# A change to a kernel

A Trainium2 kernel in raw Bass. Each change is traced through the code before it is run; then its result is given, and at the end why.

## The inputs

The reference program's inputs, by name, type and shape:

~~~text
L0_attn_x: float32 [4, 2048, 512]
L0_attn_input_weights: float32 [512, 512]
L0_attn_xis: float32 [512]
L0_attn_proj_matrix: float32 [512, 512]
L0_ffn_router_w: float32 [512, 64]
L0_ffn_gate_w: float32 [64, 512, 256]
L0_ffn_up_w: float32 [64, 512, 256]
L0_ffn_down_w: float32 [64, 256, 512]
L0_ffn_shared_gate_w: float32 [512, 256]
L0_ffn_shared_up_w: float32 [512, 256]
L0_ffn_shared_down_w: float32 [256, 512]
~~~

## The kernel

This version passes the check below. Parts that the changes do not touch are left out, as marked.

~~~python
from contextlib import ExitStack
import concourse.bass as bass
from concourse import mybir
ALU = mybir.AluOpType
ACT = mybir.ActivationFunctionType
F32 = mybir.dt.float32
F32R = mybir.dt.float32r
BF16 = mybir.dt.bfloat16
I32 = mybir.dt.int32
U32 = mybir.dt.uint32
AX_X = mybir.AxisListType.X
P = 128
H = 512
HB = H // P
TOKENS = 8192
GROUP = 512
J = GROUP // P
GROUPS = TOKENS // GROUP
E = 64
EG = 8
RG = E // EG
TOP_GROUPS = 4
K = 8
CAP = 256
CB = CAP // P
I = 256
IB = I // P
SCALE = 2.5
EPS = 1e-5
RSQRT_SEED = 0x5F3759DF
SLOTS = E * CAP
SPARE = CAP
ROW = H + E
GU = 2 * HB * I
DN = IB * H
OUTSIDE = 2 * SLOTS
SCATTER = 16 * J * K
class Turn:
    def __init__(self, i, b, odd=0):
        self.i, self.b, self.odd = i, b, odd
        self.n = 2 * i + b
        self.q = 2 * odd + b
    def next(self):
        return Turn(self.i, 1, self.odd) if self.b == 0 else Turn(self.i + 1, 0, 1 - self.odd)
    def prev(self):
        return Turn(self.i, 0, self.odd) if self.b == 1 else Turn(self.i - 1, 1, 1 - self.odd)
def turn(n):
    return Turn(n // 2, n % 2, n // 2 % 2)
def four(i, k):
    return Turn(i + k // 2, k % 2, 1 - k // 2)
def at_least(eng, sem, value):
    if not (isinstance(value, int) and value <= 0):
        eng.wait_ge(sem, value)
def build(nc, x, iw, xis, proj, router_w, gate_w, up_w, down_w, sgate_w, sup_w, sdown_w, out):
    with ExitStack() as ctx:
        def sb(name, shape, dt=F32):
            return ctx.enter_context(nc.sbuf_tensor(name, shape, dt))
        def ps(name, shape):
            return ctx.enter_context(nc.psum_tensor(name, shape, F32))
        def sem(name):
            return ctx.enter_context(nc.semaphore(name))
        rows = nc.dram_tensor("rows", [TOKENS + SPARE, ROW], F32).ap()
        slot_token = nc.dram_tensor("slot_token", [SLOTS, 1], F32).ap()
        ident = sb("ident", [P, P])
        fold = sb("fold", [P, E])
        before = sb("before", [P, P], BF16)
# ... lines 67 to 87 left out
        corr_row = sb("corr_row", [3, H], F32R)
        xbuf = [sb(f"xbuf{b}", [P, J, H]) for b in range(2)]
        xn = sb("xn", [P, J, H])
        xt_hi = [sb(f"xt_hi{b}", [P, HB, GROUP], F32R) for b in range(2)]
        xt_lo = [sb(f"xt_lo{b}", [P, HB, GROUP], F32R) for b in range(2)]
        wait_carrier = sb("wait_carrier", [P, 1])
        pool_carrier = sb("pool_carrier", [P, 1])
# ... lines 95 to 142 left out
        square = hid
        iw_raw = raw[1][:, 0:HB * H].rearrange("p (c d) -> p c d", c=HB)
        zeros = outs[0][:].rearrange("p a h -> p (a h)")[:, 0:ROW]
        no_token_i = outs[1][0:E, 0, 0:CAP].bitcast(I32)
        no_token = outs[1][0:E, 1, 0:CAP]
        xe = [xbuf[b][:].rearrange("p j h -> p (j h)")[:, 0:CB * ROW].rearrange("p (c h) -> p c h", c=CB)
              for b in range(2)]
        egu_hi = [proj_hi[:].rearrange("p a b -> p (a b)"), sgu_hi[:, :]]
        egu_lo = [proj_lo[:].rearrange("p a b -> p (a b)"), sgu_lo[:, :]]
        edn_hi = [sdn_hi[:, :], feat_hi[:, 0:IB, :].rearrange("p a b -> p (a b)")]
        edn_lo = [sdn_lo[:, :], feat_lo[:, 0:IB, :].rearrange("p a b -> p (a b)")]
        ptr = ps("ptr", [P, 2, 512])
        pmm2 = ps("pmm", [P, 2, 512])
        pout2 = ps("pout", [P, 2, 512])
        pmm = [pmm2[:, b, :] for b in range(2)]
        pout = [pout2[:, b, :] for b in range(2)]
        plog = ps("plog", [P, 512])
        ppos = ps("ppos", [P, 512])
        ptr_e = ptr[:].rearrange("p a b -> p (a b)").rearrange("p (h c) -> p h c", h=HB)
        ident_made = sem("ident_made")
        consts_made = sem("consts_made")
        ab_made = sem("ab_made")
        iw_norm_made = sem("iw_norm_made")
        iw_norm_turned = sem("iw_norm_turned")
        pool_step = sem("pool_step")
        xis_loaded = sem("xis_loaded")
        proj_loaded = sem("proj_loaded")
        iw_loaded = sem("iw_loaded")
        router_loaded = sem("router_loaded")
        table_made = sem("table_made")
        xis_turned = sem("xis_turned")
        corr3_made = sem("corr3_made")
        corr_turned = sem("corr_turned")
        corr_row_made = sem("corr_row_made")
        ab2_exp = sem("ab2_exp")
        ab2_made = sem("ab2_made")
        router_hi_made = sem("router_hi_made")
        router_made = sem("router_made")
        shared_hi_made = sem("shared_hi_made")
        shared_lo_made = sem("shared_lo_made")
        vec_step = sem("vec_step")
        x_loaded = [sem(f"x_loaded{b}") for b in range(2)]
        moments_made = sem("moments_made")
        xn_made = sem("xn_made")
        norm3_made = sem("norm3_made")
        xn_stored = sem("xn_stored")
        w_made = sem("w_made")
        w_stored = sem("w_stored")
        turned = sem("turned")
        xt_hi_made = sem("xt_hi_made")
        xt_lo_made = sem("xt_lo_made")
        norm_row_made = sem("norm_row_made")
        dot_done = sem("dot_done")
# ... lines 196 to 210 left out
        logits_t_made = sem("logits_t_made")
        expn_made = sem("expn_made")
        chosen_made = sem("chosen_made")
        pos_done = sem("pos_done")
        slots_made = sem("slots_made")
        scattered = [sem(f"scattered{b}") for b in range(2)]
        slot_rows_loaded = sem("slot_rows_loaded")
# ... lines 218 to 246 left out
        def _(sp):
            def load_x(g):
                sp.dma_start(xbuf[g.b][:], x_groups[g.n]).then_inc(x_loaded[g.b], 16)
            def load_gate_up(b, gate, up):
                sp.dma_start(raw[b][:, 0:GU // 2].rearrange("p (c i) -> p c i", c=HB),
                             gate.rearrange("(c p) i -> p c i", p=P)).then_inc(gu_loaded[b], 16)
                sp.dma_start(raw[b][:, GU // 2:GU].rearrange("p (c i) -> p c i", c=HB),
                             up.rearrange("(c p) i -> p c i", p=P)).then_inc(gu_loaded[b], 16)
            def load_down(b, down):
                sp.dma_start(raw[b][:, GU:].rearrange("p (c h) -> p c h", c=IB),
                             down.rearrange("(c p) h -> p c h", p=P)).then_inc(dn_loaded[b], 16)
            def store_xn(g):
                sp.wait_ge(xn_made, g.n + 1)
                sp.dma_start(rows_groups[g.n][:, :, 0:H], xn[:]).then_inc(xn_stored, 16)
            def store_w(g):
                sp.wait_ge(w_made, g.n + 1)
                sp.dma_start(rows_groups[g.n][:, :, H:ROW], weight[:]).then_inc(w_stored, 16)
            def load_residual(g):
                for a in range(2):
                    at_least(sp, out_stored[a], 16 * g.n)
                    sp.dma_start(outs[a][:], x_halves[g.n, a]).then_inc(residual_loaded[a], 16)
            def store_out(g, a):
                sp.wait_ge(out_free, 2 + J * g.n + 2 * a + 2)
                sp.dma_start(out_halves[g.n, a], outs[a][:]).then_inc(out_stored[a], 16)
            def group(g, load=True, last=False):
                load_residual(g)
                if load:
                    load_x(Turn(g.i + 1, g.b))
                if not last:
                    store_xn(g.next())
                store_out(g, 0)
                if not last:
                    store_w(g.next())
                store_out(g, 1)
            sp.dma_start(xis_row[:], xis.rearrange("(c p) -> c p", p=P)).then_inc(xis_loaded, 16)
            sp.dma_start(xbuf[1][:], proj.rearrange("(c p) d -> p c d", p=P)).then_inc(proj_loaded, 16)
            sp.dma_start(iw_raw, iw.rearrange("(c p) d -> p c d", p=P)).then_inc(iw_loaded, 16)
            load_x(turn(0))
            sp.dma_start(router_raw, router_w.rearrange("(c p) e -> p c e", p=P)).then_inc(router_loaded, 16)
            load_gate_up(0, sgate_w, sup_w)
            load_down(0, sdown_w)
            sp.wait_ge(consts_made, 1)
            sp.dma_start(slot_token.rearrange("(e s) o -> e (s o)", s=CAP), no_token).then_inc(table_made, 16)
            for c in range(SPARE // P):
                at = slice(TOKENS + c * P, TOKENS + (c + 1) * P)
                sp.dma_start(rows[at, :], zeros).then_inc(table_made, 16)
                sp.dma_start(out[at, :], zeros[:, 0:H]).then_inc(table_made, 16)
            sp.wait_ge(turned, 2)
            load_x(turn(1))
            sp.wait_ge(iw_norm_turned, 1)
            load_gate_up(1, gate_w[1], up_w[1])
            load_down(1, down_w[1])
            store_xn(turn(0))
            sp.wait_ge(shared_lo_made, 2)
            load_gate_up(0, gate_w[0], up_w[0])
            load_down(0, down_w[0])
            sp.wait_ge(table_made, 16 * (1 + 2 * SPARE // P))
            store_w(turn(0))
            group(turn(0))
            group(turn(1))
            with sp.Fori(1, GROUPS // 2 - 1) as i:
                for b in range(2):
                    group(Turn(i, b))
            group(turn(GROUPS - 2), load=False)
            load_residual(turn(GROUPS - 1))
            for b in range(2):
# ... lines 313 to 317 left out
            def refill(e):
                b = e.b
                sp.wait_ge(egu_hi_made, e.n - 1)
                sp.wait_ge(egu_lo_made, e.n - 1)
                load_gate_up(b, gate_w[e.n], up_w[e.n])
                sp.wait_ge(edn_hi_made, e.n - 1)
                sp.wait_ge(edn_lo_made, e.n - 1)
                load_down(b, down_w[e.n])
# ... lines 326 to 329 left out
        def _(act):
            copy = ACT.Copy
            def features(s, r, hi, scale=None):
                act.wait_ge(dot_done, HB * s + r + 1)
                at_least(act, feat_lo_made, HB * s + r - 1)
                act.activation(feat[:, r % 2], pmm[r % 2], ACT.Exp, scale=ab[:, r:r + 1]).then_inc(exp_done, 1)
                act.wait_ge(exp_done, HB * s + r + 1)
                if scale is None:
                    act.activation(hi[:, r, :], feat[:, r % 2], copy).then_inc(feat_hi_made, 1)
                else:
                    act.activation(hi[:, r, :], feat[:, r % 2], copy, scale=scale).then_inc(feat_hi_made, 1)
            def hidden(g, i):
                act.wait_ge(gate_done, IB * g.n + i + 1)
                at_least(act, hid_made, IB * g.n + i)
                act.activation(gate_t[:], pmm[0], ACT.Tanh, scale=0.5).then_inc(tanh_done, 1)
            def hidden_hi(g, i):
                act.wait_ge(hid_made, IB * g.n + i + 1)
                act.activation(shid_hi[:, i, :], hid[:], copy).then_inc(hid_hi_made, 1)
            def copy_logits(g):
                act.wait_ge(logits_t_done, g.n + 1)
                at_least(act, chosen_made, g.n)
                act.activation(logits_t, plog[:], copy).then_inc(logits_t_made, 1)
            def exp_logits(g):
                act.wait_ge(logits_done, g.n + 1)
                act.activation(expn[:].rearrange("p j e -> p (j e)"), plog[:, 0:J * E], ACT.Exp,
                               scale=-1.0).then_inc(expn_made, 1)
            def hi_half(n, half, dst, psum=ptr):
                act.wait_ge(turned, 2 * n + half + 1)
                act.activation(dst[:, 2 * half:2 * half + 2, :], psum[:], copy).then_inc(xt_hi_made, 1)
            def hi_norm(g):
                act.activation(norm_row[g.b][:], ppos[0:3, :], copy).then_inc(norm_row_made, 1)
            def group(g, last=False):
                nxt = g.next()
                for r in range(HB):
                    features(1 + g.n, r, feat_hi)
                if not last:
                    hi_half(nxt.n + 2, 0, xt_hi[nxt.b])
                hidden(g, 0)
                if not last:
                    hi_half(nxt.n + 2, 1, xt_hi[nxt.b])
                    hi_norm(nxt)
                hidden_hi(g, 0)
                if not last:
                    copy_logits(nxt)
                if not last:
                    exp_logits(nxt)
                hidden(g, 1)
                hidden_hi(g, 1)
            act.wait_ge(ab_made, 1)
            act.activation(ab2[:], ab[:], ACT.Exp, scale=2.0).then_inc(ab2_exp, 1)
            def square_sum(r):
                ins = act.activation(square[:] if r % 2 == 0 else gate_t[:], iw_raw[:, r, :], ACT.Square,
                                     accum_out=iw_norm[:, r:r + 1])
                if r >= 1:
                    ins.then_inc(iw_norm_made, 1)
                    act.wait_ge(iw_norm_made, r)
            hi_half(0, 0, proj_hi, ptr)
            act.wait_ge(iw_loaded, 16)
            square_sum(0)
            hi_half(0, 1, proj_hi, pmm2)
            for half in range(2):
                hi_half(1, half, xt_hi[1], (pout2, ptr)[half])
            for r in range(1, HB):
                square_sum(r)
            act.wait_ge(corr_turned, 1)
            act.activation(corr_row[:], ppos[0:3, :], copy).then_inc(corr_row_made, 1)
            act.wait_ge(iw_norm_turned, 1)
            hi_norm(turn(1))
            act.wait_ge(router_loaded, 16)
            act.activation(router[:, :, 0:E], router_raw, copy).then_inc(router_hi_made, 1)
            act.wait_ge(ab2_made, 1)
            features(0, 0, wt_hi, scale=ab2[:, 0:1])
            act.wait_ge(gu_loaded[0], 32)
            act.activation(sgu_hi[:], raw[0][:, 0:GU], copy).then_inc(shared_hi_made, 1)
            features(0, 1, wt_hi, scale=ab2[:, 1:2])
            features(0, 2, wt_hi, scale=ab2[:, 2:3])
            for half in range(2):
                hi_half(2, half, xt_hi[0], (pout2, ptr)[half])
            hi_norm(turn(0))
            features(0, 3, wt_hi, scale=ab2[:, 3:4])
            copy_logits(turn(0))
            exp_logits(turn(0))
            act.wait_ge(dn_loaded[0], 16)
            act.activation(sdn_hi[:], raw[0][:, GU:], copy).then_inc(shared_hi_made, 1)
            group(turn(0))
            group(turn(1))
# ... lines 416 to 420 left out
            def gate_up_hi(e):
                act.wait_ge(gu_loaded[e.b], 32 * (e.i + (2 if e.b == 0 else 1)))
                act.activation(egu_hi[e.b], raw[e.b][:, 0:GU], copy).then_inc(egu_hi_made, 1)
            def down_hi(e):
                act.wait_ge(dn_loaded[e.b], 16 * (e.i + (2 if e.b == 0 else 1)))
                act.activation(edn_hi[e.b], raw[e.b][:, GU:], copy).then_inc(edn_hi_made, 1)
            def e_turned_hi(e):
                act.wait_ge(e_turned, e.n + 1)
                act.activation(xt_hi[e.b][:, :, 0:CAP], ptr_e, copy).then_inc(e_xt_hi_made, 1)
            def e_silu(e):
                act.wait_ge(e_gate_done, e.n + 1)
                at_least(act, e_hid_made, e.n)
                act.activation(gate_t[:], pmm[0], ACT.Silu).then_inc(silu_done, 1)
            def e_hidden_hi(e):
                act.wait_ge(e_hid_made, e.n + 1)
                act.activation(hid_hi[:, e.b].rearrange("p a b -> p (a b)"), hid[:], copy).then_inc(
                    e_hid_hi_made, 1)
            def e_out(e):
                act.wait_ge(slot_w_made, e.n + 1)
                at_least(act, added, 16 * CB * (e.n - 1))
                for c in range(CB):
                    act.wait_ge(down_done, CB * e.n + c + 1)
                    act.activation(outs[e.b][:, c], pout[c], copy, scale=slot_w[e.q][:, c:c + 1]).then_inc(
                        e_out_made, 1)
            def stage(e, next_rows=True, next_weights=True, out_prev=True):
                if next_rows:
                    e_turned_hi(e.next())
                if next_weights:
                    gate_up_hi(e.next())
                e_silu(e)
                down_hi(e)
                e_hidden_hi(e)
                if out_prev:
                    e_out(e.prev())
# ... lines 455 to 458 left out
            e_turned_hi(turn(0))
            stage(turn(0), next_weights=False, out_prev=False)
            for b in range(2):
                act.wait_ge(out_stored[b], 16 * GROUPS)
# ... lines 463 to 466 left out
            stage(turn(E - 2))
            stage(turn(E - 1), next_rows=False, next_weights=False)
            e_out(turn(E - 1))
        @block.vector
        def _(dve):
            steps = [0]
            def step(ins, base=0, apart=False):
                ins.then_inc(vec_step, 1)
                steps[0] += 1
                dve.wait_ge(vec_step, base + steps[0])
                if apart:
                    dve.memset(wait_carrier[:], 0.0)
            def split_norm(norm, base=0):
                step(dve.tensor_copy(norm_r[:], norm[:]), base)
                dve.tensor_copy(norm3[:, :, 0:2], norm_r[:].bitcast(F32).unsqueeze(2).to_broadcast([P, J, 2]))
                dve.tensor_tensor(norm3[:, :, 2], norm[:], norm_r[:].bitcast(F32), ALU.subtract).then_inc(
                    norm3_made, 1)
            def lo_half(n, half, hi, lo, psum=ptr):
                dve.wait_ge(xt_hi_made, 2 * n + half + 1)
                at = slice(2 * half, 2 * half + 2)
                dve.tensor_tensor(lo[:, at, :], psum[:], hi[:, at, :].bitcast(F32), ALU.subtract).then_inc(
                    xt_lo_made, 1)
            def features_lo(s, r, hi, lo, scale=1.0):
                dve.wait_ge(feat_hi_made, HB * s + r + 1)
                if isinstance(scale, float):
                    ins = dve.tensor_tensor(lo[:, r, :], feat[:, r % 2], hi[:, r, :].bitcast(F32), ALU.subtract)
                else:
                    ins = dve.scalar_tensor_tensor(out=lo[:, r, :], in0=feat[:, r % 2], scalar=scale,
                                                   in1=hi[:, r, :].bitcast(F32), op0=ALU.mult,
                                                   op1=ALU.subtract)
                ins.then_inc(feat_lo_made, 1)
            def moments(g):
                dve.wait_ge(x_loaded[g.b], 16 * (g.i + 1))
                for j in range(J):
                    ins = dve.bn_stats(stats[:, j, :], xbuf[g.b][:, j, :])
                ins.then_inc(moments_made, 1)
            def deviations(g, base):
                dve.wait_ge(moments_made, g.n + 1)
                dve.memset(wait_carrier[:], 0.0)
                for j in range(J):
                    ins = dve.bn_aggr(mean_var[:, j, :], stats[:, j, :])
                step(ins, base)
                step(dve.tensor_scalar(var_eps[:], mean_var[:, :, 1], EPS, None, ALU.add), base)
                step(dve.tensor_scalar(rstd2[:].bitcast(I32), var_eps[:].bitcast(I32), 1, None,
                                       ALU.arith_shift_right), base)
                step(dve.tensor_scalar(rstd[:].bitcast(I32), rstd2[:].bitcast(I32), -1.0,
                                       float(RSQRT_SEED), ALU.mult, ALU.add), base)
                for _ in range(3):
                    step(dve.tensor_tensor(rstd2[:], rstd[:], rstd[:], ALU.mult), base)
                    step(dve.scalar_tensor_tensor(out=rstd2[:], in0=rstd2[:], scalar=-0.5, in1=var_eps[:],
                                                  op0=ALU.mult, op1=ALU.mult), base)
                    step(dve.scalar_tensor_tensor(out=rstd[:], in0=rstd2[:], scalar=1.5, in1=rstd[:],
                                                  op0=ALU.add, op1=ALU.mult), base)
            def normalise(g, base):
                dve.wait_ge(turned, 2 * (g.n + 2))
                at_least(dve, xn_stored, 16 * g.n)
                for j in range(J):
                    ins = dve.tensor_scalar(xn[:, j, :], xbuf[g.b][:, j, :], mean_var[:, j, 0:1],
                                            rstd[:, j:j + 1], ALU.subtract, ALU.mult)
                ins.then_inc(xn_made, 1)
# ... lines 527 to 530 left out
            def scores(g, base):
                dve.wait_ge(expn_made, g.n + 1)
                step(dve.tensor_scalar(expn[:], expn[:], 1.0, None, ALU.add), base)
                step(dve.reciprocal(score[:], expn[:]), base)
            def best_in_group(base):
                step(dve.tensor_reduce(gmax[:], score[:].rearrange("p j (g e) -> p (j g) e", e=EG), AX_X,
                                       ALU.max), base)
            def rank_groups(base):
                other = gmax[:].unsqueeze(2).to_broadcast([P, J, RG, RG])
                own = gmax[:].unsqueeze(3).to_broadcast([P, J, RG, RG])
                dve.tensor_tensor(beats[:, :, :, 0:RG], other, own, ALU.is_gt)
                step(dve.tensor_tensor(beats[:, :, :, RG:], other, own, ALU.is_equal), base)
                step(dve.tensor_tensor(beats[:, :, :, RG:], beats[:, :, :, RG:],
                                       lower[:].unsqueeze(1).to_broadcast([P, J, RG, RG]), ALU.mult), base)
                step(dve.tensor_reduce(rank[:], beats[:].rearrange("p j g o -> p (j g) o"), AX_X, ALU.add), base)
# ... lines 546 to 558 left out
            def weigh(g, base):
                step(dve.tensor_reduce(wsum[:], top[:], AX_X, ALU.add), base)
                step(dve.tensor_scalar(wsum[:], wsum[:], 1e-9, None, ALU.max), base)
                step(dve.reciprocal(wsum[:], wsum[:]), base)
                at_least(dve, w_stored, 16 * g.n)
                step(dve.scalar_tensor_tensor(out=weight[:], in0=taken[:], scalar=0.0, in1=masked[:],
                                              op0=ALU.is_lt, op1=ALU.mult), base)
                dve.scalar_tensor_tensor(out=weight[:], in0=weight[:], scalar=SCALE,
                                         in1=wsum[:].unsqueeze(2).to_broadcast([P, J, E]),
                                         op0=ALU.mult, op1=ALU.mult).then_inc(w_made, 1)
                step(dve.tensor_reduce(nchosen[:], chosen[:].rearrange("p j e -> p e j"), AX_X, ALU.add), base)
            def place(g, base, psum=ppos[:, 0:J * E]):
                pos = psum.rearrange("p (j e) -> p j e", j=J)
                dve.wait_ge(pos_done, g.n + 1)
                dve.tensor_tensor(earlier[1 - g.b][:], earlier[g.b][:], nchosen[:], ALU.add)
                dve.scalar_tensor_tensor(out=masked[:], in0=pos, scalar=float(CAP), in1=chosen[:],
                                         op0=ALU.is_lt, op1=ALU.mult)
                step(dve.tensor_tensor(key[:], expert_base[:].unsqueeze(1).to_broadcast([P, J, E]), pos,
                                       ALU.subtract), base)
                step(dve.tensor_tensor(key[:], key[:], masked[:], ALU.mult), base, apart=True)
                for j in range(J):
                    ins = dve.max(key8[:, j, :], key[:, j, :])
                step(ins, base)
                at_least(dve, scattered[g.b], SCATTER * g.i)
                dve.tensor_scalar(slots[g.b][:], key8[:], -1.0, float(OUTSIDE), ALU.mult, ALU.add).then_inc(
                    slots_made, 1)
            def hidden(g, i, base):
                dve.wait_ge(tanh_done, IB * g.n + i + 1)
                step(dve.scalar_tensor_tensor(out=gate_a[:], in0=gate_t[:], scalar=1.0, in1=pmm[0],
                                              op0=ALU.add, op1=ALU.mult), base)
                dve.wait_ge(up_done, IB * g.n + i + 1)
                at_least(dve, hid_hi_made, IB * g.n + i)
                dve.scalar_tensor_tensor(out=hid[:], in0=gate_a[:], scalar=0.5, in1=pmm[1],
                                         op0=ALU.mult, op1=ALU.mult).then_inc(hid_made, 1)
            def hidden_lo(g, i):
                dve.wait_ge(hid_hi_made, IB * g.n + i + 1)
                dve.tensor_tensor(shid_lo[:, i, :], hid[:], shid_hi[:, i, :].bitcast(F32),
                                  ALU.subtract).then_inc(hid_lo_made, 1)
            def output(g, j):
                dve.wait_ge(out_done, J * g.n + j + 1)
                dve.wait_ge(residual_loaded[j // 2], 16 * (g.n + 1))
                tile = outs[j // 2][:, j % 2, :]
                dve.tensor_tensor(tile, pout[j % 2], tile, ALU.add).then_inc(out_free, 1)
            def group(g, base, before_last=False, last=False):
                nxt = g.next()
                features_lo(1 + g.n, 0, feat_hi, feat_lo)
                if not last:
                    deviations(nxt, base)
                features_lo(1 + g.n, 1, feat_hi, feat_lo)
                if not last:
                    normalise(nxt, base)
                features_lo(1 + g.n, 2, feat_hi, feat_lo)
                features_lo(1 + g.n, 3, feat_hi, feat_lo)
                if not last:
                    lo_half(nxt.n + 2, 0, xt_hi[nxt.b], xt_lo[nxt.b])
                    lo_half(nxt.n + 2, 1, xt_hi[nxt.b], xt_lo[nxt.b])
                hidden(g, 0, base)
                hidden_lo(g, 0)
                outputs(g, base, before_last, last)
            def outputs(g, base, before_last=False, last=False):
                nxt = g.next()
                if not last:
                    scores(nxt, base)
                    best_in_group(base)
                    rank_groups(base)
                hidden(g, 1, base)
                if not last:
                    choose(nxt, base)
                hidden_lo(g, 1)
                if not last:
                    weigh(nxt, base)
                output(g, 0)
                if not last:
                    place(nxt, base)
                output(g, 1)
                if last:
                    gate_up_lo(turn(0))
                    dve.wait_ge(slot_rows_turned, 1)
                    dve.tensor_copy(slot_cols[:], plog[:, 0:P]).then_inc(slot_cols_made, 1)
                elif not before_last:
                    moments(Turn(g.i + 1, g.b))
                output(g, 2)
                if last:
                    gate_up_lo(turn(1))
                output(g, 3)
            def gate_up_lo(e):
                dve.wait_ge(egu_hi_made, e.n + 1)
                dve.tensor_tensor(egu_lo[e.b], raw[e.b][:, 0:GU], egu_hi[e.b].bitcast(F32),
                                  ALU.subtract).then_inc(egu_lo_made, 1)
# ... lines 648 to 652 left out
            step(dve.tensor_copy(corr_r[:], corr[:]))
            dve.tensor_copy(corr3[:, :, 0], corr_r[:].bitcast(F32))
            dve.tensor_copy(corr3[:, :, 2], corr_r[:].bitcast(F32))
            dve.tensor_tensor(corr3[:, :, 1], corr[:], corr_r[:].bitcast(F32), ALU.subtract).then_inc(
                corr3_made, 1)
            dve.wait_ge(ab2_exp, 1)
            dve.tensor_scalar(ab2[:], ab2[:], 1.0 / H, None, ALU.mult).then_inc(ab2_made, 1)
            for half in range(2):
                lo_half(0, half, proj_hi, proj_lo, (ptr, pmm2)[half])
            for half in range(2):
                lo_half(1, half, xt_hi[1], xt_lo[1], (pout2, ptr)[half])
            dve.wait_ge(iw_norm_made, HB - 1)
            split_norm(iw_norm)
            moments(turn(0))
            deviations(turn(0), 0)
            dve.wait_ge(iw_norm_turned, 1)
            normalise(turn(0), 0)
            dve.wait_ge(ab2_made, 1)
            features_lo(0, 0, wt_hi, wt_lo, scale=ab2[:, 0:1])
            features_lo(0, 1, wt_hi, wt_lo, scale=ab2[:, 1:2])
            dve.wait_ge(router_hi_made, 1)
            dve.tensor_tensor(router[:, :, E:], router_raw, router[:, :, 0:E].bitcast(F32),
                              ALU.subtract).then_inc(router_made, 1)
            moments(turn(1))
            features_lo(0, 2, wt_hi, wt_lo, scale=ab2[:, 2:3])
            for half in range(2):
                lo_half(2, half, xt_hi[0], xt_lo[0], (pout2, ptr)[half])
            features_lo(0, 3, wt_hi, wt_lo, scale=ab2[:, 3:4])
            deviations(turn(1), 0)
            dve.wait_ge(consts_made, 1)
            scores(turn(0), 0)
            def first_group(g, base):
                nxt = g.next()
                features_lo(1, 0, feat_hi, feat_lo)
                best_in_group(base)
                rank_groups(base)
                features_lo(1, 1, feat_hi, feat_lo)
                normalise(nxt, base)
                features_lo(1, 2, feat_hi, feat_lo)
                choose(g, base)
                features_lo(1, 3, feat_hi, feat_lo)
                lo_half(nxt.n + 2, 0, xt_hi[nxt.b], xt_lo[nxt.b])
                weigh(g, base)
                place(g, base, plog[:, J * E:])
                lo_half(nxt.n + 2, 1, xt_hi[nxt.b], xt_lo[nxt.b])
                hidden(g, 0, base)
                hidden_lo(g, 0)
                outputs(g, base)
            start, per_group = steps[0], 35
            steps[0] = 0
            first_group(turn(0), start)
            start += steps[0] - per_group
            steps[0] = 0
            group(turn(1), start + per_group)
            with dve.Fori(1, GROUPS // 2 - 1) as i:
                for b in range(2):
                    steps[0] = 0
                    group(Turn(i, b), start + per_group * (2 * i + b))
                    assert steps[0] == per_group, steps
            steps[0] = 0
            group(turn(GROUPS - 2), start + per_group * (GROUPS - 2), before_last=True)
            steps[0] = 0
            group(turn(GROUPS - 1), start + per_group * (GROUPS - 1), last=True)
            def down_lo(e):
                dve.wait_ge(edn_hi_made, e.n + 1)
                dve.tensor_tensor(edn_lo[e.b], raw[e.b][:, GU:], edn_hi[e.b].bitcast(F32),
                                  ALU.subtract).then_inc(edn_lo_made, 1)
            def e_turned_lo(e):
                dve.wait_ge(e_xt_hi_made, e.n + 1)
                dve.tensor_tensor(xt_lo[e.b][:, :, 0:CAP], ptr_e, xt_hi[e.b][:, :, 0:CAP].bitcast(F32),
                                  ALU.subtract).then_inc(e_xt_lo_made, 1)
            def slot_weights(e):
                at_least(dve, e_out_made, CB * (e.n - 3))
                dve.tensor_copy(slot_w[e.q][:].unsqueeze(2), xe[e.b][:, :, bass.ds(H + e.n, 1)]).then_inc(
                    slot_w_made, 1)
            def e_hidden(e):
                dve.wait_ge(silu_done, e.n + 1)
                dve.wait_ge(e_up_done, e.n + 1)
                at_least(dve, e_hid_hi_made, e.n)
                at_least(dve, e_hid_lo_made, e.n)
                dve.tensor_tensor(hid[:], gate_t[:], pmm[1], ALU.mult).then_inc(e_hid_made, 1)
            def e_hidden_lo(e):
                dve.wait_ge(e_hid_hi_made, e.n + 1)
                dve.tensor_tensor(hid_lo[:, e.b].rearrange("p a b -> p (a b)"), hid[:],
                                  hid_hi[:, e.b].rearrange("p a b -> p (a b)").bitcast(F32),
                                  ALU.subtract).then_inc(e_hid_lo_made, 1)
            def stage(e, next_rows=True, next_weights=True):
                if next_rows:
                    e_turned_lo(e.next())
                    slot_weights(e.next())
                if next_weights:
                    gate_up_lo(e.next())
                e_hidden(e)
                down_lo(e)
                e_hidden_lo(e)
            e_turned_lo(turn(0))
            slot_weights(turn(0))
            stage(turn(0), next_weights=False)
            stage(turn(1))
            with dve.Fori(1, E // 2 - 2, 2) as i:
                for k in range(4):
                    stage(four(i, k))
            stage(turn(E - 2))
            stage(turn(E - 1), next_rows=False, next_weights=False)
        @block.tensor
        def _(pe):
            def products(psum, pairs, first=True, final=True):
                for n, (lh, ll, rh, rl) in enumerate(pairs):
                    pe.matmul(psum, lh, rh, start=first and n == 0, stop=False)
                    pe.matmul(psum, lh, rl, start=False, stop=False)
                    ins = pe.matmul(psum, ll, rh, start=False, stop=final and n == len(pairs) - 1)
                return ins
            def turn_half(n, src, half, small=None, psum=ptr, free=None):
                at_least(pe, xt_lo_made, 2 * n + half if free is None else free)
                for h in range(2):
                    for j in range(J):
                        at = (2 * half + h) * P
                        ins = pe.transpose(psum[:, h, j * P:(j + 1) * P], src[:, j, at:at + P], ident[:])
                if small is not None:
                    ins = turn_small(small)
                ins.then_inc(turned, 1)
            def turn_small(small):
                for j in range(J):
                    ins = pe.transpose(ppos[0:3, j * P:(j + 1) * P], small[:, j, :], ident[:])
                return ins
            def dots(s, r, hi, lo, row):
                projected(r, hi, lo)
                less_norm(r, row)
            def projected(r, hi, lo):
                at = slice(r * P, (r + 1) * P)
                products(pmm[r % 2], [(proj_hi[:, d, at], proj_lo[:, d, at], hi[:, d, :], lo[:, d, :])
                                         for d in range(HB)], final=False)
            def less_norm(r, row):
                pe.matmul(pmm[r % 2], corr_row[:, r * P:(r + 1) * P], row[:], start=False,
                          stop=True).then_inc(dot_done, 1)
            def dense_dots(g):
                pe.wait_ge(xt_lo_made, 2 * (g.n + 2) + 2)
                pe.wait_ge(norm_row_made, g.n + 2)
                for r in range(HB):
                    if r < 2:
                        at_least(pe, hid_made, IB * g.n)
                    pe.wait_ge(exp_done, HB * (g.n + 1) + r - 1)
                    dots(1 + g.n, r, xt_hi[g.b], xt_lo[g.b], norm_row[g.b])
            def shared_products(g, i, m, blocks=range(HB)):
                if 0 not in blocks:
                    pass
                elif i == 0:
                    pe.wait_ge(exp_done, HB * (g.n + 2) - 1 + m)
                else:
                    pe.wait_ge(hid_made, IB * g.n + 1)
                final = HB - 1 in blocks
                at = [slice(m * HB * I + h * I + i * P, m * HB * I + h * I + (i + 1) * P) for h in range(HB)]
                ins = products(pmm[m], [(sgu_hi[:, at[h]], sgu_lo[:, at[h]], xt_hi[g.b][:, h, :],
                                         xt_lo[g.b][:, h, :]) for h in blocks],
                               first=0 in blocks, final=final)
                if final:
                    ins.then_inc((gate_done, up_done)[m], 1)
            def logits(g):
                pe.wait_ge(xt_lo_made, 2 * (g.n + 2) + 2)
                at_least(pe, expn_made, g.n)
                for h in range(HB):
                    for part in (xt_hi, xt_lo):
                        ins = pe.matmul(plog[:], router[:, h, :], part[g.b][:, h, :],
                                        start=(h == 0 and part is xt_hi),
                                        stop=(h == HB - 1 and part is xt_lo))
                ins.then_inc(logits_t_done, 1)
            def fold_logits(g):
                pe.wait_ge(logits_t_made, g.n + 1)
                for j in range(J):
                    ins = pe.matmul(plog[:, j * E:(j + 1) * E], logits_t[:, j * P:(j + 1) * P], fold[:],
                                    start=True, stop=True)
                ins.then_inc(logits_done, 1)
            def positions(g, psum=ppos[:, 0:J * E]):
                pe.wait_ge(chosen_made, g.n + 1)
                pe.wait_ge(norm_row_made, g.n + 2)
                at_least(pe, slots_made, g.n)
                pos = psum.rearrange("p (j e) -> p j e", j=J)
                pe.matmul(pos, before[:], chosen[:], start=True, stop=False)
                for k in range(1, J):
                    pe.matmul(pos[:, k:, :], ones[:], chosen[:, 0:J - k, :], start=False, stop=False)
                pe.matmul(pos, ones[:], earlier[g.b][:].unsqueeze(1).to_broadcast([P, J, E]), start=False,
                          stop=True).then_inc(pos_done, 1)
            def attention(g, j):
                at = slice(j * P, (j + 1) * P)
                pe.wait_ge(feat_lo_made, HB * (g.n + 2))
                pe.wait_ge(out_free, J * g.n + j + 1)
                products(pout[j % 2], [(feat_hi[:, r, at], feat_lo[:, r, at], wt_hi[:, r, :], wt_lo[:, r, :])
                                          for r in range(HB)], final=False)
            def shared_down(g, j):
                at = slice(j * P, (j + 1) * P)
                pe.wait_ge(hid_lo_made, IB * (g.n + 1))
                products(pout[j % 2], [(shid_hi[:, i, at], shid_lo[:, i, at], sdn_hi[:, i * H:(i + 1) * H],
                                           sdn_lo[:, i * H:(i + 1) * H]) for i in range(IB)],
                         first=False).then_inc(out_done, 1)
            def output(g, j):
                attention(g, j)
                shared_down(g, j)
            def group(g):
                nxt = g.next()
                first = isinstance(g.n, int) and g.n == 0
                dense_dots(g)
                pe.wait_ge(xn_made, nxt.n + 1)
                pe.wait_ge(norm3_made, nxt.n + 2)
                turn_half(nxt.n + 2, xn, 0)
                if first:
                    pe.wait_ge(shared_lo_made, 1)
                shared_products(g, 0, 0)
                if first:
                    pe.wait_ge(norm_row_made, 2)
                else:
                    pe.wait_ge(slots_made, nxt.n)
                turn_half(nxt.n + 2, xn, 1, norm3)
                if first:
                    pe.wait_ge(expn_made, 1)
                    positions(g, plog[:, J * E:])
                shared_products(g, 0, 1)
                if first:
                    pe.wait_ge(slots_made, 1)
                logits(nxt)
                shared_products(g, 1, 0, (0, 1))
                fold_logits(nxt)
                shared_products(g, 1, 0, (2, 3))
                shared_products(g, 1, 1)
                attention(g, 0)
                attention(g, 1)
                positions(nxt)
                if first:
                    pe.wait_ge(shared_lo_made, 2)
                shared_down(g, 0)
                shared_down(g, 1)
                output(g, 2)
                output(g, 3)
            def last_group(g):
                dense_dots(g)
                for m in range(2):
                    shared_products(g, 0, m)
                attention(g, 0)
                for m in range(2):
                    shared_products(g, 1, m)
                attention(g, 1)
                shared_down(g, 0)
                shared_down(g, 1)
                output(g, 2)
                pe.wait_ge(slot_rows_loaded, 16)
                pe.wait_ge(expn_made, GROUPS)
                pe.transpose(plog[:, 0:P], slot_rows, ident[:]).then_inc(slot_rows_turned, 1)
                output(g, 3)
            pe.wait_ge(ident_made, 1)
            pe.wait_ge(xis_loaded, 16)
            pe.transpose(ppos[:, 0:HB], xis_row[:], ident[0:HB, 0:HB]).then_inc(xis_turned, 1)
            pe.wait_ge(proj_loaded, 16)
            turn_half(0, xbuf[1], 0, free=0)
            turn_half(0, xbuf[1], 1, psum=pmm2, free=0)
            pe.wait_ge(corr3_made, 1)
            for r in range(HB):
                ins = pe.transpose(ppos[0:3, r * P:(r + 1) * P], corr3[:, r, :], ident[:])
            ins.then_inc(corr_turned, 1)
            pe.wait_ge(iw_loaded, 16)
            turn_half(1, iw_raw, 0, psum=pout2, free=0)
            turn_half(1, iw_raw, 1, free=1)
            pe.wait_ge(xt_lo_made, 4)
            projected(0, xt_hi[1], xt_lo[1])
            pe.wait_ge(norm3_made, 1)
            pe.wait_ge(corr_row_made, 1)
            turn_small(norm3).then_inc(iw_norm_turned, 1)
            projected(1, xt_hi[1], xt_lo[1])
            pe.wait_ge(norm_row_made, 1)
            for r in range(2):
                less_norm(r, norm_row[1])
            for r in range(2, HB):
                pe.wait_ge(exp_done, r - 1)
                if r == HB - 1:
                    pe.wait_ge(xn_made, 1)
                    turn_half(2, xn, 0, psum=pout2, free=3)
                    pe.wait_ge(norm3_made, 2)
                    turn_half(2, xn, 1, norm3, free=4)
                dots(0, r, xt_hi[1], xt_lo[1], norm_row[1])
            pe.wait_ge(router_made, 1)
            logits(turn(0))
            pe.wait_ge(consts_made, 1)
            fold_logits(turn(0))
            group(turn(0))
            group(turn(1))
            with pe.Fori(1, GROUPS // 2 - 1) as i:
                for b in range(2):
                    group(Turn(i, b))
            group(turn(GROUPS - 2))
            last_group(turn(GROUPS - 1))
            def e_turn(e):
                pe.wait_ge(gathered[e.b], 16 * CB * (e.i + 1))
                at_least(pe, e_xt_lo_made, e.n)
                for h in range(HB):
                    for c in range(CB):
                        ins = pe.transpose(ptr_e[:, h, c * P:(c + 1) * P], xe[e.b][:, c, h * P:(h + 1) * P],
                                           ident[:])
                ins.then_inc(e_turned, 1)
            def e_gate_up(e, parts=(0, 1)):
                pe.wait_ge(e_xt_lo_made, e.n + 1)
                pe.wait_ge(egu_lo_made, e.n + 1)
                at_least(pe, e_hid_made, e.n)
                for m in parts:
                    for i in range(IB):
                        at = [slice(m * HB * I + h * I + i * P, m * HB * I + h * I + (i + 1) * P)
                              for h in range(HB)]
                        ins = products(pmm[m][:, i * CAP:(i + 1) * CAP], [
                            (egu_hi[e.b][:, at[h]], egu_lo[e.b][:, at[h]], xt_hi[e.b][:, h, 0:CAP],
                             xt_lo[e.b][:, h, 0:CAP]) for h in range(HB)])
                    ins.then_inc((e_gate_done, e_up_done)[m], 1)
            def e_down(e):
                pe.wait_ge(e_hid_lo_made, e.n + 1)
                pe.wait_ge(edn_lo_made, e.n + 1)
                for c in range(CB):
                    at_least(pe, e_out_made, CB * (e.n - 1) + c + 1)
                    at = slice(c * P, (c + 1) * P)
                    products(pout[c], [
                        (hid_hi[:, e.b, i, at], hid_lo[:, e.b, i, at], edn_hi[e.b][:, i * H:(i + 1) * H],
                         edn_lo[e.b][:, i * H:(i + 1) * H]) for i in range(IB)]).then_inc(down_done, 1)
            e_turn(turn(0))
# ... lines 971 to 990 left out
        def _(pool):
            steps = [0]
            def step(ins):
                ins.then_inc(pool_step, 1)
                steps[0] += 1
            def wait_apart(sem, value, sink=pool_sink):
                pool.wait_ge(sem, value)
                pool.tensor_tensor(sink[:], pool_carrier[:], pool_carrier[:], ALU.add)
# ... lines 999 to 1030 left out
            with pool.Fori(0, GROUPS // 2) as i:
                for b in range(2):
                    g = Turn(i, b)
                    pool.wait_ge(slots_made, g.n + 1)
                    pool.tensor_copy(ids[b][:], token_ids[:, bass.ds(J * g.n, J)]).then_inc(idx_copied, 1)
                    wait_apart(idx_copied, g.n + 1)
                    for j in range(J):
                        for k in range(K):
                            pool.indirect_dma_start(
                                out=slot_token, out_offset=bass.IndirectOffsetOnAxis(
                                    ap=slots[b][:, j, k:k + 1], axis=0),
                                in_=ids[b][:, j:j + 1], in_offset=None, bounds_check=last_slot,
                                oob_is_err=False).then_inc(scattered[b], 16)
            def gather(e, copied):
                pool.tensor_copy(gidx[e.b][:], slot_cols[:, bass.ds(CB * e.n, CB)]).then_inc(idx_copied, 1)
                wait_apart(idx_copied, copied)
                for c in range(CB):
                    pool.indirect_dma_start(
                        out=xe[e.b][:, c, :], out_offset=None, in_=rows,
                        in_offset=bass.IndirectOffsetOnAxis(ap=gidx[e.b][:, c:c + 1], axis=0),
                        bounds_check=last_row, oob_is_err=True).then_inc(gathered[e.b], 16)
# ... lines 1052 to 1071 left out
            def stage(e):
                wait_apart(slot_w_made, e.n + 2, pool_sink2)
                nxt = e.next()
                gather(Turn(nxt.i + 1, nxt.b), GROUPS + 2 * e.n + 3)
                add_rows(e.prev(), GROUPS + 2 * e.n + 4)
# ... lines 1077 to 1082 left out
_INS = ['L0_attn_x', 'L0_attn_input_weights', 'L0_attn_xis', 'L0_attn_proj_matrix', 'L0_ffn_router_w',
        'L0_ffn_gate_w', 'L0_ffn_up_w', 'L0_ffn_down_w', 'L0_ffn_shared_gate_w', 'L0_ffn_shared_up_w',
        'L0_ffn_shared_down_w']
def kernel(**inputs):
# ... lines 1087 to 1089 left out
    from concourse.bass_utils import run_bass_kernel_spmd as _run
    nc = _bacc.Bacc("TRN2", target_bir_lowering=False, num_devices=1)
    arrays, args = {}, []
    for name in _INS:
        a = _np.ascontiguousarray(inputs[name])
        arrays[f"in_{name}_dram"] = a
        args.append(nc.dram_tensor(f"in_{name}_dram", a.shape, _mybir.dt.from_np(a.dtype), kind="ExternalInput").ap())
    args.append(nc.dram_tensor("out_0_dram", (TOKENS + SPARE, H), _mybir.dt.from_np(_np.dtype("float32")),
# ... lines 1098 to 1102 left out
~~~

## The check

Each version is built for the chip and then run in the instruction-level simulator with its race detector on. The run must end, and the outputs must be finite and agree with the reference within bounds. A version can fail by a data race, a semaphore race, a deadlock, NaN or inf, wrong values, a read of memory that it has not written, or a refusal by the build. The simulator fills memory that was never written with NaN and refuses most reads of bytes that still belong to an earlier tile. The race detector takes semaphore waits and drains, with what follows from them, as order. Queue order serves between TensorE's matmuls and transposes, except in the row-tile case below; on another engine it does not order a compute instruction's write after an earlier compute instruction's read, whatever the distance. It also counts as data races, when nothing orders them, two engines on one PSUM bank and 32-partition quadrant, reads included; two matmuls from different row tiles of one tiling mode into one bank and quadrant; and two Pool instructions in which different Q7 cores both read or both write the same 16 partitions, the cores being counted from each operand's start partition. A wait on an engine's compute instruction covers its earlier compute instructions. Most reads of SBUF or PSUM bytes last written under another tensor's name are refused, padding included.

## Change 1, to the kernel above

~~~diff
--- before.py
+++ after.py
@@ -279,8 +279,11 @@
                     store_w(g.next())
                 store_out(g, 1)
             sp.dma_start(xis_row[:], xis.rearrange("(c p) -> c p", p=P)).then_inc(xis_loaded, 16)
-            sp.dma_start(xbuf[1][:], proj.rearrange("(c p) d -> p c d", p=P)).then_inc(proj_loaded, 16)
-            sp.dma_start(iw_raw, iw.rearrange("(c p) d -> p c d", p=P)).then_inc(iw_loaded, 16)
+            for source, place, loaded in ((proj, xbuf[1], proj_loaded), (iw, iw_raw, iw_loaded)):
+                for half in range(2):
+                    at = slice(half * H // 2, (half + 1) * H // 2)
+                    sp.dma_start(place[:, :, at], source.rearrange("(c p) d -> p c d", p=P)[:, :, at]).then_inc(
+                        loaded, 16)
             load_x(turn(0))
             sp.dma_start(router_raw, router_w.rearrange("(c p) e -> p c e", p=P)).then_inc(router_loaded, 16)
             load_gate_up(0, sgate_w, sup_w)
@@ -384,7 +387,7 @@
                     ins.then_inc(iw_norm_made, 1)
                     act.wait_ge(iw_norm_made, r)
             hi_half(0, 0, proj_hi, ptr)
-            act.wait_ge(iw_loaded, 16)
+            act.wait_ge(iw_loaded, 32)
             square_sum(0)
             hi_half(0, 1, proj_hi, pmm2)
             for half in range(2):
@@ -673,11 +676,11 @@
             dve.wait_ge(router_hi_made, 1)
             dve.tensor_tensor(router[:, :, E:], router_raw, router[:, :, 0:E].bitcast(F32),
                               ALU.subtract).then_inc(router_made, 1)
-            moments(turn(1))
             features_lo(0, 2, wt_hi, wt_lo, scale=ab2[:, 2:3])
             for half in range(2):
                 lo_half(2, half, xt_hi[0], xt_lo[0], (pout2, ptr)[half])
             features_lo(0, 3, wt_hi, wt_lo, scale=ab2[:, 3:4])
+            moments(turn(1))
             deviations(turn(1), 0)
             dve.wait_ge(consts_made, 1)
             scores(turn(0), 0)
@@ -693,10 +696,10 @@
                 features_lo(1, 3, feat_hi, feat_lo)
                 lo_half(nxt.n + 2, 0, xt_hi[nxt.b], xt_lo[nxt.b])
                 weigh(g, base)
-                place(g, base, plog[:, J * E:])
                 lo_half(nxt.n + 2, 1, xt_hi[nxt.b], xt_lo[nxt.b])
                 hidden(g, 0, base)
                 hidden_lo(g, 0)
+                place(g, base, pout[1][:, 0:J * E])
                 outputs(g, base)
             start, per_group = steps[0], 35
             steps[0] = 0
@@ -778,17 +781,17 @@
             def dots(s, r, hi, lo, row):
                 projected(r, hi, lo)
                 less_norm(r, row)
-            def projected(r, hi, lo):
+            def projected(r, hi, lo, blocks=range(HB)):
                 at = slice(r * P, (r + 1) * P)
                 products(pmm[r % 2], [(proj_hi[:, d, at], proj_lo[:, d, at], hi[:, d, :], lo[:, d, :])
-                                         for d in range(HB)], final=False)
+                                         for d in blocks], first=0 in blocks, final=False)
             def less_norm(r, row):
                 pe.matmul(pmm[r % 2], corr_row[:, r * P:(r + 1) * P], row[:], start=False,
                           stop=True).then_inc(dot_done, 1)
-            def dense_dots(g):
+            def dense_dots(g, blocks=range(HB)):
                 pe.wait_ge(xt_lo_made, 2 * (g.n + 2) + 2)
                 pe.wait_ge(norm_row_made, g.n + 2)
-                for r in range(HB):
+                for r in blocks:
                     if r < 2:
                         at_least(pe, hid_made, IB * g.n)
                     pe.wait_ge(exp_done, HB * (g.n + 1) + r - 1)
@@ -850,7 +853,7 @@
             def group(g):
                 nxt = g.next()
                 first = isinstance(g.n, int) and g.n == 0
-                dense_dots(g)
+                dense_dots(g, range(1 if first else 0, HB))
                 pe.wait_ge(xn_made, nxt.n + 1)
                 pe.wait_ge(norm3_made, nxt.n + 2)
                 turn_half(nxt.n + 2, xn, 0)
@@ -863,17 +866,16 @@
                     pe.wait_ge(slots_made, nxt.n)
                 turn_half(nxt.n + 2, xn, 1, norm3)
                 if first:
-                    pe.wait_ge(expn_made, 1)
-                    positions(g, plog[:, J * E:])
+                    positions(g, pout[1][:, 0:J * E])
                 shared_products(g, 0, 1)
-                if first:
-                    pe.wait_ge(slots_made, 1)
                 logits(nxt)
                 shared_products(g, 1, 0, (0, 1))
                 fold_logits(nxt)
                 shared_products(g, 1, 0, (2, 3))
                 shared_products(g, 1, 1)
                 attention(g, 0)
+                if first:
+                    pe.wait_ge(slots_made, 1)
                 attention(g, 1)
                 positions(nxt)
                 if first:
@@ -902,6 +904,7 @@
             pe.transpose(ppos[:, 0:HB], xis_row[:], ident[0:HB, 0:HB]).then_inc(xis_turned, 1)
             pe.wait_ge(proj_loaded, 16)
             turn_half(0, xbuf[1], 0, free=0)
+            pe.wait_ge(proj_loaded, 32)
             turn_half(0, xbuf[1], 1, psum=pmm2, free=0)
             pe.wait_ge(corr3_made, 1)
             for r in range(HB):
@@ -909,9 +912,12 @@
             ins.then_inc(corr_turned, 1)
             pe.wait_ge(iw_loaded, 16)
             turn_half(1, iw_raw, 0, psum=pout2, free=0)
+            pe.wait_ge(iw_loaded, 32)
             turn_half(1, iw_raw, 1, free=1)
+            pe.wait_ge(xt_lo_made, 3)
+            projected(0, xt_hi[1], xt_lo[1], (0, 1))
             pe.wait_ge(xt_lo_made, 4)
-            projected(0, xt_hi[1], xt_lo[1])
+            projected(0, xt_hi[1], xt_lo[1], (2, 3))
             pe.wait_ge(norm3_made, 1)
             pe.wait_ge(corr_row_made, 1)
             turn_small(norm3).then_inc(iw_norm_turned, 1)
@@ -929,6 +935,7 @@
                 dots(0, r, xt_hi[1], xt_lo[1], norm_row[1])
             pe.wait_ge(router_made, 1)
             logits(turn(0))
+            dense_dots(turn(0), (0,))
             pe.wait_ge(consts_made, 1)
             fold_logits(turn(0))
             group(turn(0))
~~~

### Trace

1. The hunks in order.
   - SP: the `proj` load into `xbuf[1]` and the `iw` load into `iw_raw` (a view of `raw[1]`) become two DMAs each, columns 0:256 then 256:512. Both DMAs of a pair add 16 to one semaphore (`proj_loaded`, `iw_loaded`).
   - ACT: its wait on `iw_loaded` goes from 16 to 32.
   - DVE: `moments(turn(1))` moves below `features_lo(0, 3, ...)`.
   - DVE `first_group`: `place` moves after `hidden_lo(g, 0)` and reads `pout[1][:, 0:J * E]`, no longer `plog[:, J * E:]`.
   - PE: `projected` and `dense_dots` gain `blocks`. For group 0, r=0 is left out of `group`.
   - PE `group`, first only: `positions` goes to `pout[1]`, the `expn_made` 1 wait goes, and the `slots_made` 1 wait moves before `attention(g, 1)`.
   - PE start: `proj_loaded` is awaited at 16, then 32. So is `iw_loaded`. `projected(0, ...)` is split at `xt_lo_made` 3 and 4.
   - PE: `dense_dots(turn(0), (0,))` is issued after `logits(turn(0))`.

2. Shapes of the split loads. `slice(half * H // 2, (half + 1) * H // 2)` gives 0:256 and 256:512. Destination `place[:, :, at]` is [128, 4, 256] and the source view is the same shape, so 16 engines are used per DMA. `turn_half` with half 0 reads `src[:, j, at:at + P]` at 0 and 128. Half 1 reads 256 and 384. The halves agree with the columns, so the geometry holds.

3. Does a value of 16 on `proj_loaded` identify the first DMA? SP issues the two `proj` DMAs back to back: the loop has no wait between them. Each contributes +16 to the same semaphore, final value 32. PE runs `pe.wait_ge(proj_loaded, 16)` and then transposes `xbuf[1][:, j, 0:256]`. The Trainium skill's DMA page says the 16 is made of separate +1 increments from engines that finish independently, and that two DMAs in flight on one semaphore let a wait for the first be met by the second's early increments. For example, 12 increments from half 0 and 4 from half 1 make 16 while four engines of half 0 have not landed. That the two share a queue does not help: the same page says completion is not FIFO per issuing engine. The wait at 16 can therefore be met by different increments, and nothing else on PE's path orders half 0's write before the transpose; `ident_made` and `xis_loaded` concern other tiles. This is a fault.

4. Is the same true of `iw_loaded`? `pe.wait_ge(iw_loaded, 16)` precedes `turn_half(1, iw_raw, 0, psum=pout2, free=0)`, with both `iw` DMAs issued without a wait between. Before it come `corr3_made` and the `proj_loaded` 32 wait, neither of which covers `iw`. The same fault occurs again. ACT's `iw_loaded` 32 before `square_sum(0)` is the complete total and is sound.

5. Do other partial waits on a shared count exist in the passing code that would make this pattern acceptable? `gu_loaded[0]` receives two DMAs and is awaited at 32. `table_made` is awaited at 16 * (1 + 2 * SPARE // P) = 80, which is all five DMAs. `gathered` is awaited at 16 * CB * (e.i + 1), the whole pair. `residual_loaded` has one semaphore per half. All the printed ones wait for the total, unlike the new 16s.

6. The split projection. `projected(0, ..., (0, 1))` needs `xt_hi[1]` and `xt_lo[1]` blocks 0 and 1, finished by the third `lo_half` increment, and `proj_hi`/`proj_lo`, finished at 2. `pmm[0]` was read by the half-1 turn of `proj`, done at `xt_lo_made` 2. `first=0 in blocks` gives start on block 0 only, and the second call continues with `first=False`. `less_norm` closes the group. Sound.

7. The moved `moments(turn(1))`. It writes `stats`, whose earlier reads in `deviations(turn(0), 0)` ended with stepped waits. Its successor `deviations(turn(1), 0)` waits `moments_made` 2. `xbuf[1]` is filled by `load_x(turn(1))` after `turned` 2. Closed.

8. The early `dense_dots(turn(0), (0,))`. It waits `xt_lo_made` 6, `norm_row_made` 2 and `exp_done` 4 + 0 - 1 = 3. The last is `features(0, 2)`, the previous reader of `pmm[0]`. ACT reaches `hi_norm(turn(0))` and that exp before `copy_logits(turn(0))`, which itself needs only the already issued `logits`. No cycle. The remaining r=1 waits `exp_done` 4 in `group`. Closed.

9. `positions` in `pout[1]`. Its last use was `turn_half(2, xn, 0, psum=pout2, free=3)`, read by ACT and by DVE up to `xt_lo_made` 5. PE has waited for 6. `attention(g, 0)` writes `pout[0]`, another bank. `attention(g, 1)` starts after `slots_made` 1, and `place`'s reads of `pos` precede that increment through stepped waits. No bank conflict.

10. The removed waits on `plog`. `logits(nxt)` with nxt.n = 1 still does `at_least(pe, expn_made, 1)`, so `exp_logits(turn(0))` has read the bank. `place` no longer reads `plog`, so dropping `slots_made` there is consistent. `logits_t` is a view whose definition is left out; `copy_logits` still waits `chosen_made` 1, and what else it overlays is not shown.

11. Could the later `place` deadlock? DVE runs `hidden(g, 0)` waiting `tanh_done` 1 and `up_done` 1. PE issues `shared_products(g, 0, 1)` after `positions`, which needs only `chosen_made` 1 and `norm_row_made` 2. `choose` precedes `lo_half(3, 0)` on DVE. `hidden_lo` needs ACT's `hidden_hi(g, 0)`, which follows `hi_norm(nxt)`, fed by `turn_half(3, xn, 1, norm3)` at `xt_lo_made` 7. `place` then has `pos_done` 1, and PE's `slots_made` 1 follows. No cycle. The step count of `first_group` is unchanged by reordering.

12. Weighing. The PSUM moves, the split products and the reordered DVE work close. The waits at 16 on `proj_loaded` and, later, `iw_loaded` do not: two unordered DMAs feed each semaphore, and a partial count names neither. The first met is `proj_loaded`, at PE's first large transposes. It exists on every schedule as an ambiguous wait, because both DMAs are issued with nothing between. The resulting read of `xbuf[1]` is also unordered, but the direct form is a wait that different increments can meet. The forecast is a semaphore race. The residual doubt is whether the detector credits same-queue DMAs with order.

Verdict before the run: it fails with a semaphore race (chance of passing: 13 in 100).

### Result

The version failed with a semaphore race.

~~~text
SemaphoreRace: PE (I-2188) waits for semaphore $107 proj_loaded >= 16, which can be met by SP (I-53) (incremented it to 16) and also by SP (I-54) (incremented it to 32): on hardware the wait may pass after either.
~~~

## Trying a fix

Step 3 found it: the message's I-53 and I-54 are the two `proj` halves, and either can supply the 16 that PE awaits on `proj_loaded`. Step 4's `iw_loaded` has the same slip. A repair needs one semaphore per half, which keeps the early half-0 turns.

~~~diff
--- before.py
+++ after.py
@@ -167,6 +167,6 @@
         pool_step = sem("pool_step")
         xis_loaded = sem("xis_loaded")
-        proj_loaded = sem("proj_loaded")
-        iw_loaded = sem("iw_loaded")
+        proj_loaded = [sem(f"proj_loaded{half}") for half in range(2)]
+        iw_loaded = [sem(f"iw_loaded{half}") for half in range(2)]
         router_loaded = sem("router_loaded")
         table_made = sem("table_made")
@@ -284,5 +284,5 @@
                     at = slice(half * H // 2, (half + 1) * H // 2)
                     sp.dma_start(place[:, :, at], source.rearrange("(c p) d -> p c d", p=P)[:, :, at]).then_inc(
-                        loaded, 16)
+                        loaded[half], 16)
             load_x(turn(0))
             sp.dma_start(router_raw, router_w.rearrange("(c p) e -> p c e", p=P)).then_inc(router_loaded, 16)
@@ -388,5 +388,6 @@
                     act.wait_ge(iw_norm_made, r)
             hi_half(0, 0, proj_hi, ptr)
-            act.wait_ge(iw_loaded, 32)
+            for half in range(2):
+                act.wait_ge(iw_loaded[half], 16)
             square_sum(0)
             hi_half(0, 1, proj_hi, pmm2)
@@ -903,7 +904,7 @@
             pe.wait_ge(xis_loaded, 16)
             pe.transpose(ppos[:, 0:HB], xis_row[:], ident[0:HB, 0:HB]).then_inc(xis_turned, 1)
-            pe.wait_ge(proj_loaded, 16)
+            pe.wait_ge(proj_loaded[0], 16)
             turn_half(0, xbuf[1], 0, free=0)
-            pe.wait_ge(proj_loaded, 32)
+            pe.wait_ge(proj_loaded[1], 16)
             turn_half(0, xbuf[1], 1, psum=pmm2, free=0)
             pe.wait_ge(corr3_made, 1)
@@ -911,7 +912,7 @@
                 ins = pe.transpose(ppos[0:3, r * P:(r + 1) * P], corr3[:, r, :], ident[:])
             ins.then_inc(corr_turned, 1)
-            pe.wait_ge(iw_loaded, 16)
+            pe.wait_ge(iw_loaded[0], 16)
             turn_half(1, iw_raw, 0, psum=pout2, free=0)
-            pe.wait_ge(iw_loaded, 32)
+            pe.wait_ge(iw_loaded[1], 16)
             turn_half(1, iw_raw, 1, free=1)
             pe.wait_ge(xt_lo_made, 3)
~~~

Each semaphore now has one DMA and a full count of 16, so every wait names the half that PE transposes next. ACT waits for both `iw` halves before `square_sum(0)`. Two more semaphores are taken, and a left-out use of either name would break the build. The moved `positions` and `place` might hide a second fault, with `logits_t` likely the weakest point, since its overlay is not printed. The printed orders close, so a pass is likely. Chance of passing: 83 in 100.

The patched version passed the check.

The run confirms that one semaphore per half removes the race on `proj_loaded` and that the program passes the check; it was not run on a chip. The fault is cured: each 16 is now one DMA's full count. Nothing of the change is given up, at the cost of two more semaphores. A semaphore per half is not the only repair: waiting for 32 before the half-0 turns would also be sound, but would give up their early start. The `iw_loaded` edits were not run alone. The forecast's remark on `logits_t` is a guess at left-out lines. The printed code shows no other place to mend.

## Why change 1 failed

The Trainium skill's DMA page gives the deciding rule: transfers in flight together that are awaited one by one need a semaphore each, since completion is not FIFO per issuing engine. Before the change one DMA loaded all of `proj` and one all of `iw`, so each wait was for the whole total and could mean nothing else. A chip can meet the fault too: by the same page the wait can pass with part of half 0 not landed, so the transposes could read stale bytes (not run).

The trace in hindsight. The forecast of a semaphore race was right, and step 3 decided it. One clause of step 6 is wrong, and nothing rested on it: the half-1 turn of `proj` writes `pmm[0]`, and its readers are ACT's `hi_half(0, 1, proj_hi, pmm2)` and DVE's `lo_half` of that half, which ends at `xt_lo_made` 2, so the conclusion holds.

The result settles the doubt in step 12 for this wait: the detector takes the increments of these two DMAs, issued back to back from SP on one semaphore, as unordered. The fault of step 4 is not named in the message; the patched version does not have it, because `iw_loaded` is split there as well. Step 10 left open what `logits_t` overlays, as its definition is left out; the verdict did not rest on that, and the patched version passed with the moved `positions` and `place` in it.

To carry over. When one DMA is split so that a consumer can start on the first part, check whether both parts increment one semaphore while in flight together: only the full total is then a sound wait. Waiting for a single part needs its own semaphore, or a second DMA that is issued only after the first one's full count has been awaited.
